# A change to a kernel

A Trainium2 kernel in raw Bass. Each change is traced through the code before it is run; then its result is given, and at the end why.

## The inputs

From the reference program:

~~~python
kernel_name = 'mk_macaron_d2_jaxref_r8_e247c4'
~~~

The reference program's inputs, by name, type and shape:

~~~text
L0_attn_x: float32 [4, 1024, 128]
L0_attn_router_w: float32 [128, 4]
L0_attn_in_w: float32 [4, 128, 772]
L0_attn_conv_w: float32 [4, 512, 4]
L0_attn_conv_b: float32 [4, 512]
L0_attn_dt_bias: float32 [4, 4]
L0_attn_A_log: float32 [4, 4]
L0_attn_D_skip: float32 [4, 4]
L0_attn_norm_w: float32 [4, 256]
L0_attn_out_w: float32 [4, 256, 128]
L0_ffn_w1s: float32 [128, 512]
L0_ffn_w2s: float32 [128, 512]
L0_ffn_w3s: float32 [512, 128]
L0_ffn_W1: float32 [8, 128, 512]
L0_ffn_W2: float32 [8, 128, 512]
L0_ffn_W3: float32 [8, 512, 128]
L0_ffn_Wg: float32 [128, 8]
L1_attn_w_q: float32 [16, 128]
L1_attn_b_q: float32 [16]
L1_attn_w_k: float32 [16, 128]
L1_attn_b_k: float32 [16]
L1_ffn_W1: float32 [8, 128, 512]
L1_ffn_b1: float32 [8, 512]
L1_ffn_W2: float32 [8, 512, 128]
L1_ffn_b2: float32 [8, 128]
L1_ffn_Wg: float32 [128, 8]
L1_ffn_bg: float32 [8]
~~~

## The kernel

This version passes the check below. Parts that the changes do not touch are left out, as marked.

~~~python
import numpy as np
import concourse.bass as bass
from concourse import mybir
from contextlib import ExitStack
F32 = mybir.dt.float32
BF16 = mybir.dt.bfloat16
I32 = mybir.dt.int32
U32 = mybir.dt.uint32
ALU = mybir.AluOpType
ACT = mybir.ActivationFunctionType
AX = mybir.AxisListType
ds = bass.ds
STAGES = ("ffn0", "mamba", "ffn0", "ffn1", "attn", "ffn1")
P = 128
D = 128
BATCH, SEQ = 4, 1024
TOK = BATCH * SEQ
NT = TOK // P
# ... lines 19 to 24 left out
ME, MH = 4, 4
ZW, CW = 256, 512
HD = ZW // MH
MEH = ME * MH
# ... lines 29 to 31 left out
LEAD = 4
class Signal:
    def __init__(self, nc, ctx, name, unit=1, lead=LEAD):
        self.sem = ctx.enter_context(nc.semaphore(name))
        self.unit = unit
        self.base = self.lead = lead * unit
    def at(self, n):
        return n * self.unit + self.base
    def close(self, total):
        self.base += total * self.unit
class Bench:
# ... lines 43 to 51 left out
    def counter(self, name, unit=1, lead=LEAD):
        if name not in self.counters:
            self.counters[name] = Signal(self.nc, self.ctx, name, unit, lead)
            self.new.append(self.counters[name])
        return self.counters[name]
    def settle(self, eng):
        eng.sem_inc(self.counters["settled"].sem, 1)
    def start(self):
        if self.new:
            with self.nc.Block() as block:
                @block.sync
                def _(sp):
                    for s in self.new:
                        if s.lead:
                            sp.sem_inc(s.sem, s.lead)
# ... lines 67 to 87 left out
def rounds(eng, n, lag, ring, step, fetch=None):
    def fixed(t):
        return lambda behind: (t - behind, (t - behind) % ring, (t - behind) // ring) if 0 <= t - behind < n else None
    full = (n - lag) // ring
    for t in range(lag):
        step(fixed(t), lambda behind: fetch(t, 1, behind)[0])
    with eng.Fori(0, full) as i:
        held = {}
        def ahead(q):
            def expert(behind):
                if behind not in held:
                    held[behind] = fetch(i * ring + lag, ring, behind)
                return held[behind][q]
            return expert
        for q in range(ring):
            step(lambda behind: (i * ring + (lag + q - behind), (lag + q - behind) % ring,
                                 i + (lag + q - behind) // ring), ahead(q))
    for t in range(lag + full * ring, n + lag):
        step(fixed(t), lambda behind: fetch(t, 1, behind)[0])
def weave(eng, groups, units, ahead, behind, step):
    def fixed(t):
        return lambda d: divmod(t + d, units) if 0 <= t + d < groups * units else None
    for t in range(-ahead, behind):
        step(fixed(t))
    with eng.Fori(0, groups - 1) as g:
        for u in range(behind, units + behind):
            step(lambda d: (g + (u + d) // units, (u + d) % units))
    for t in range((groups - 1) * units + behind, groups * units + behind):
        step(fixed(t))
def prepare(k, router, nr, loads, keep_rows):
    with ExitStack() as stack:
        back = k.scope(stack)("back", [P, NG, k.pending, GRP, D]) if k.pending else None
        normalised(k, back, router, nr, loads, keep_rows)
def normalised(k, back, router, nr, loads, keep_rows):
    nc = k.nc
    top, x, xn = k.pending, k.x, k.xn
    k.pending = 0
    weights_in = k.counter("weights_in", 16)
    var_ready, rstd_ready, xn_ready = (k.counter(n) for n in ("prep_var_ready", "prep_rstd_ready", "prep_xn_ready"))
    own, pool_own = k.counter("prep_vector_step"), k.counter("prep_pool_step")
    transposed, xt_copied, routed, logits_kept = (
        k.counter(n) for n in ("prep_transposed", "prep_xt_copied", "prep_routed", "prep_logits_kept"))
    stored = k.counter("prep_stored", 16)
# ... lines 131 to 135 left out
    with nc.Block() as block:
        @block.vector
        def _(dve):
            V = nc.vector
            def statistics(g):
                r = g % 2
                take_back(k, dve, g, top, back, returned)
                for j in range(GRP):
                    ins = V.bn_stats(stat[:, r, j, :], x[:, (g * GRP + j) * D:(g * GRP + j + 1) * D])
# ... lines 145 to 149 left out
            def normalise(g):
                r = g % 2
                dve.wait_ge(rstd_ready.sem, rstd_ready.at(g + 1))
                for j in range(GRP):
                    t = g * GRP + j
                    ins = V.tensor_scalar(xn[:, t, :], x[:, t * D:(t + 1) * D],
# ... lines 156 to 173 left out
        def _(sp):
# ... lines 175 to 177 left out
            if keep_rows:
                for g in range(NG):
                    sp.wait_ge(xn_ready.sem, xn_ready.at(g + 1))
                    sp.dma_start(rows[:, g * GRP:(g + 1) * GRP, :], xn[:, g * GRP:(g + 1) * GRP, :]).then_inc(stored.sem, 16)
                sp.wait_ge(stored.sem, stored.at(NG))
# ... lines 183 to 225 left out
    if keep_rows:
        stored.close(NG)
    close_back(k, top, returned)
def back_counters(k):
    k.first_added, k.added = k.counter("back_first_added"), k.counter("back_added")
    return [k.counter(f"back_returned{g}", 16) for g in range(NG)]
def bring_back(k, sp, top, back, returned):
    if not top:
        return
    kept = k.y_rows[0:TOK * top, :].rearrange("(p c t) d -> p c t d", p=P, c=top)
    for g in range(NG):
        for c in range(top):
            sp.dma_start(back[:, g, c], kept[:, c, g * GRP:(g + 1) * GRP, :]).then_inc(returned[g].sem, 16)
def take_back(k, dve, g, top, back, returned):
    if not top:
        return
    V = k.nc.vector
    dve.wait_ge(returned[g].sem, returned[g].at(top))
    if top == 1:
        xg = k.x[:, g * GRP * D:(g + 1) * GRP * D]
# ... lines 246 to 249 left out
    for c in range(top):
        for j in range(GRP):
            t = g * GRP + j
            xt = k.x[:, t * D:(t + 1) * D]
# ... lines 254 to 266 left out
def route(k, top, slots, alone):
    nc = k.nc
    own = k.counter("route_vector_step")
    marks, counted = k.counter("route_marks_ready"), k.counter("route_counted")
    weights, expd = k.counter("route_difference_ready"), k.counter("route_exp_done")
# ... lines 272 to 278 left out
    V = nc.vector
    k.start()
    with nc.Block() as block:
        @block.vector
        def _(dve):
            do = Chain(dve, own)
            logit, eq, sel = L3, r3[4], [r3[0], r3[1]]
            for c in range(top):
                do(V.tensor_reduce(k.best[:, c, :], logit, AX.X, ALU.max))
                do(V.tensor_tensor(eq, logit, bcast(k.best[:, c, :], 2, NE), ALU.is_equal))
                do(V.tensor_tensor(eq, eq, bcast(k.falling[:, :], 1, NT), ALU.mult))
                do(V.tensor_reduce(k.small[:, 0:NT], eq, AX.X, ALU.max))
                do(V.tensor_tensor(sel[c], eq, bcast(k.small[:, 0:NT], 2, NE), ALU.is_equal))
# ... lines 292 to 326 left out
            do(V.tensor_scalar(k.erow[:, 0:slots], k.iota[:, 0:slots], k.e8[:, 1, 1:2], None, ALU.is_ge))
            for e in range(2, NE):
                do(V.scalar_tensor_tensor(k.erow[:, 0:slots], k.iota[:, 0:slots], k.e8[:, 1, e:e + 1],
                                          k.erow[:, 0:slots], ALU.is_ge, ALU.add))
            for shift in range(4):
                do(V.tensor_copy(k.slot_expert[:, shift, shift:shift + slots], k.erow[:, 0:slots]))
            if alone:
                with dve.Fori(0, NB // 2) as i:
                    for r in range(2):
                        place_vector(k, dve, i * 2 + r, r, slots, top)
                place_end(k, dve, NB, slots, top)
            k.route_steps = do.n
        @block.scalar
        def _(act):
            if top == 2:
                act.wait_ge(weights.sem, weights.at(1))
                nc.scalar.activation(k.small[:, 0:NT], k.small[:, 0:NT], ACT.Exp).then_inc(expd.sem, 1)
        @block.tensor
        def _(pe):
            pe.wait_ge(marks.sem, marks.at(1))
            nc.tensor.matmul(ps_rank, k.before[:, :], k.marks[:, :], start=True, stop=True)
            nc.tensor.matmul(ps_cnt, k.ones_bf[:, :], k.marks[:, :], start=True, stop=True).then_inc(counted.sem, 1)
            if alone:
                open_table(k, slots)
                with pe.Fori(0, NB // 2) as i:
                    for r in range(2):
                        place_tensor(k, pe, i * 2 + r, r, slots)
    own.close(k.route_steps)
    marks.close(1)
    counted.close(1)
    if top == 2:
        weights.close(1)
        expd.close(1)
    if alone:
        close_places(k, NB, top)
def place_counters(k):
    k.onehot, k.placed, k.place_own = (k.counter(f"place_{n}") for n in ("onehot_ready", "done", "step"))
def close_places(k, batches, top):
    k.onehot.close(batches)
    k.placed.close(batches)
    k.place_own.close(5 if top == 1 else 8)
def place_vector(k, dve, n, r, slots, top):
    V = k.nc.vector
    dve.wait_ge(k.placed.sem, k.placed.at(n - 1))
    for j in range(GRP):
        t = n * GRP + j
        V.tensor_scalar(k.oh_lane[:, r, j, :], k.iota_bf[:, 0:P], k.lo[:, ds(t, 1)], None, ALU.is_equal)
        V.tensor_scalar(k.oh_slot[:, r, j, 0:slots], k.iota_bf[:, 0:slots], k.hi[:, ds(t, 1)],
                        k.lane[:, top - 1:top], ALU.is_equal, ALU.mult)
        ins = V.tensor_scalar(k.oh_slot[:, r, j, slots:2 * slots], k.iota_bf[:, 0:slots], k.hi[:, ds(t, 1)],
                              k.tile_of[:, ds(t, 1)], ALU.is_equal, ALU.mult)
    ins.then_inc(k.onehot.sem, 1)
def place_end(k, dve, batches, slots, top):
    V, table, own = k.nc.vector, k.ps[:, 6, 0:2 * slots], k.place_own
    do = Chain(dve, own)
# ... lines 382 to 388 stand in the diff
        do(V.tensor_scalar(i, second, float(2 * NT - 1), None, ALU.add))
        do(V.tensor_single_scalar(i, i, NT - 1, ALU.bitwise_and))
        do(V.tensor_copy(tf, i))
        do(V.scalar_tensor_tensor(k.slot_token[:, 0:slots], f, 0.5, tf, ALU.mult, ALU.add))
    do(V.scalar_tensor_tensor(f, second, -1.0, f, ALU.add, ALU.add))
    if top == 1:
        do(V.tensor_scalar(k.slot_token[:, 0:slots], f, 0.0, None, ALU.max))
    do(V.tensor_tensor(k.slot_row[:, 0:slots], f, z, ALU.add))
def open_table(k, slots):
    k.nc.tensor.matmul(k.ps[:, 6, 0:2 * slots], k.ones_bf[:, :], k.zeros_bf[:, 0:2 * slots], start=True,
                       stop=False, skip_group_check=True)
def place_tensor(k, pe, n, r, slots):
    pe.wait_ge(k.onehot.sem, k.onehot.at(n + 1))
    for j in range(GRP):
        ins = k.nc.tensor.matmul(k.ps[:, 6, 0:2 * slots], k.oh_lane[:, r, j, :], k.oh_slot[:, r, j, 0:2 * slots],
                                 start=False, stop=False, skip_group_check=True)
    ins.then_inc(k.placed.sem, 1)
def shared(k, slots):
    nc = k.nc
    place_counters(k)
    up, acted, ready, down_done, added = (k.counter(f"shared_{n}") for n in ("up", "acted", "inner_ready", "down", "added"))
    w12, w3 = k.w12[:, NE, :], k.w3[:, NE]
    h1, h2, py = k.ps[:, 0:2, :], k.ps[:, 2:4, :], k.ps[:, 4:6, :]
    NU = NG * FB
    k.start()
    with nc.Block() as block:
        @block.tensor
        def _(pe):
            def up_block(g, b):
                u, r = g * FB + b, b % 2
                pe.wait_ge(ready.sem, ready.at(u - 1))
                nc.tensor.matmul(h1[:, r, :], w12[:, b * P:(b + 1) * P], k.xnT[:, ds(g * GRP * P, GRP * P)],
                                 start=True, stop=True)
                nc.tensor.matmul(h2[:, r, :], w12[:, FF + b * P:FF + (b + 1) * P],
                                 k.xnT[:, ds(g * GRP * P, GRP * P)], start=True, stop=True).then_inc(up.sem, 1)
            def down_group(g, r):
                pe.wait_ge(ready.sem, ready.at((g + 1) * FB))
                pe.wait_ge(added.sem, added.at(g - 1))
                for j in range(GRP):
                    for b in range(FB):
                        ins = nc.tensor.matmul(py[:, r, j * P:(j + 1) * P], k.inner[:, r, b, j * P:(j + 1) * P],
                                               w3[:, b, :], start=(b == 0), stop=(b == FB - 1))
                ins.then_inc(down_done.sem, 1)
            def up_group(g, r, i):
                for b in range(FB):
                    up_block(g, b)
            def down(g, r, i):
                place_tensor(k, pe, g, r, slots)
                down_group(g, r)
            open_table(k, slots)
            in_turn(pe, NG, up_group, down)
        @block.scalar
        def _(act):
            with act.Fori(0, NG) as g:
                for b in range(FB):
                    u = g * FB + b
                    act.wait_ge(up.sem, up.at(u + 1))
                    act.wait_ge(ready.sem, ready.at(u - 1))
                    nc.scalar.activation(k.gl[:, b % 2, :], h1[:, b % 2, :], ACT.Gelu).then_inc(acted.sem, 1)
        @block.vector
        def _(dve):
            def inner(g, r):
                dve.wait_ge(down_done.sem, down_done.at(g - 1))
                for b in range(FB):
                    u = g * FB + b
                    dve.wait_ge(acted.sem, acted.at(u + 1))
                    nc.vector.tensor_tensor(k.inner[:, r, b, :], k.gl[:, b % 2, :], h2[:, b % 2, :],
                                            ALU.mult).then_inc(ready.sem, 1)
            def add(g, r):
                dve.wait_ge(down_done.sem, down_done.at(g + 1))
                xg = k.x[:, ds(g * GRP * D, GRP * D)]
                nc.vector.scalar_tensor_tensor(xg, py[:, r, :], 0.5, xg, ALU.mult, ALU.add).then_inc(added.sem, 1)
            def ahead(g, r, i):
                inner(g, r)
                place_vector(k, dve, g, r, slots, 1)
            in_turn(dve, NG, ahead, lambda g, r, i: add(g, r))
            place_end(k, dve, NG, slots, 1)
            dve.wait_ge(added.sem, added.at(NG))
    for s in (up, acted, ready):
        s.close(NU)
    down_done.close(NG)
    close_places(k, NG, 1)
    added.close(NG)
def experts(k, top, slots, w_rows=None):
    nc = k.nc
# ... lines 474 to 480 stand in the diff
                                         "act_done", "inner_ready", "down_done", "y_ready"))
    biased = k.counter("slot_biased")
    ps_t, py = k.ps[:, 0:2, 0:P], k.ps[:, 6:8, 0:D]
    h1, h2 = (k.ps[:, 2:4, :], k.ps[:, 4:6, :]) if top == 1 else (k.ps[:, 2:6, :], None)
    UPS = 2 if top == 1 else RING
# ... lines 486 to 492 stand in the diff
            _, held = nc.values_load_multi_w_load_instructions(
                k.slot_expert[0:1, shift, ds(t - behind + shift, count)], engines=(engine,), min_val=0, max_val=NE - 1,
                skip_runtime_bounds_check_because="the table counts the experts whose first slot lies before a slot")
            return held
        return fetch
    k.start()
    with nc.Block() as block:
        @block.gpsimd
        def _(pool):
            def gather(s):
                q = s % AHEAD
                if s >= AHEAD:
                    pool.wait_ge(transposed.sem, transposed.at(s - AHEAD + 1))
# ... lines 506 to 528 stand in the diff
                pe.wait_ge(gathered[q].sem, gathered[q].at(n + 1))
                pe.wait_ge(gT_ready.sem, gT_ready.at(s - 1))
                nc.tensor.transpose(ps_t[:, q % 2, :], k.rows_in[:, q, :], k.ident[:, :]).then_inc(transposed.sem, 1)
            def up(s, q, n):
                r, u = q % 2, q % UPS
                pe.wait_ge(gT_ready.sem, gT_ready.at(s + 1))
                if top == 1:
                    pe.wait_ge(weights_ready.sem, weights_ready.at(s + 1))
                    pe.wait_ge(inner_ready.sem, inner_ready.at(s - 1))
                else:
                    pe.wait_ge(weights_in[q].sem, weights_in[q].at(n + 1))
                    pe.wait_ge(biased.sem, biased.at(s - 3))
                w = k.w_slot[:, r, :] if top == 1 else k.w_slot[:, q % RING, :]
                for b in range(FB):
                    ins = nc.tensor.matmul(h1[:, u, b * P:(b + 1) * P], w[:, b * P:(b + 1) * P],
                                           k.gT[:, r, :], start=True, stop=True)
                if top == 1:
                    for b in range(FB):
                        ins = nc.tensor.matmul(h2[:, u, b * P:(b + 1) * P], w[:, FF + b * P:FF + (b + 1) * P],
                                               k.gT[:, r, :], start=True, stop=True)
                ins.then_inc(up_done.sem, 1)
            def down(s, q, n, e):
                pe.wait_ge(inner_ready.sem, inner_ready.at(s + 1))
                pe.wait_ge(y_ready.sem, y_ready.at(s - 1))
                for b in range(FB):
                    ins = nc.tensor.matmul(py[:, q % 2, :], k.inner_slot[:, q % RING, b * P:(b + 1) * P],
                                           w_dn[:, ds(e * (FB * D) + b * D, D)], start=(b == 0), stop=(b == FB - 1))
                ins.then_inc(down_done.sem, 1)
            def step(at, expert):
                if at(0):
                    turn(*at(0))
                if at(1):
                    up(*at(1))
                if at(3):
                    down(*at(3), expert(3))
            rounds(pe, slots, LAG, AHEAD, step, reader(mybir.EngineType.PE))
        @block.scalar
        def _(act):
            def rows(s, q, n):
                act.wait_ge(transposed.sem, transposed.at(s + 1))
                act.wait_ge(up_done.sem, up_done.at(s - 1))
                nc.scalar.copy(k.gT[:, q % 2, :], ps_t[:, q % 2, :]).then_inc(gT_ready.sem, 1)
            def gelu(s, q, n):
                act.wait_ge(up_done.sem, up_done.at(s + 1))
                act.wait_ge(inner_ready.sem, inner_ready.at(s - 1))
                nc.scalar.activation(k.gl[:, q % 2, :], h1[:, q % 2, :], ACT.Gelu).then_inc(act_done.sem, 1)
            def gelu_or_tanh(s, q, n, e):
                act.wait_ge(biased.sem, biased.at(s + 1))
                act.wait_ge(down_done.sem, down_done.at(s - 3))
                with act.If(e % 2 == 0):
                    nc.scalar.activation(k.inner_slot[:, q, :], k.hb[:, q, :], ACT.Gelu).then_inc(act_done.sem, 1)
                with act.Else():
                    nc.scalar.activation(k.inner_slot[:, q, :], k.hb[:, q, :], ACT.Tanh, scale=0.5).then_inc(act_done.sem, 1)
            def step(at, expert):
                if at(0):
                    rows(*at(0))
                if at(1) and top == 1:
                    gelu(*at(1))
                elif at(1):
                    gelu_or_tanh(*at(1), expert(1))
            nc.scalar.activation(k.spare[:, 1:2], k.zero[:, 0:1], ACT.Gelu)
            rounds(act, slots, LAG, RING, step, reader(mybir.EngineType.Activation))
        @block.vector
        def _(dve):
            V = nc.vector
            def weights(s, q, n, e):
                dve.wait_ge(up_done.sem, up_done.at(s - 1))
                V.tensor_copy(k.w_slot[:, q % 2, 0:wide], w_up[:, ds(e * wide, wide)]).then_inc(weights_ready.sem, 1)
            def gated(s, q, n):
                dve.wait_ge(act_done.sem, act_done.at(s + 1))
                dve.wait_ge(down_done.sem, down_done.at(s - 3))
                V.tensor_tensor(k.inner_slot[:, q, :], k.gl[:, q % 2, :], h2[:, q % 2, :], ALU.mult
                                ).then_inc(inner_ready.sem, 1)
            def bias(s, q, n, e):
                dve.wait_ge(up_done.sem, up_done.at(s + 1))
                V.tensor_tensor(k.hb[:, q, :].rearrange("p (b t) -> p b t", b=FB),
                                h1[:, q, :].rearrange("p (b t) -> p b t", b=FB),
                                bcast(k.b1[:, ds(e * FB, FB)], 2, P), ALU.add).then_inc(biased.sem, 1)
            def silu(s, q, n, e):
                dve.wait_ge(act_done.sem, act_done.at(s + 1))
                dve.wait_ge(inner_ready.sem, inner_ready.at(s))
                with dve.If(e % 2 == 0):
                    dve.sem_inc(inner_ready.sem, 1)
                with dve.Else():
                    V.scalar_tensor_tensor(k.inner_slot[:, q, :], k.inner_slot[:, q, :], 1.0, k.hb[:, q, :],
# ... lines 614 to 624 stand in the diff
                if top == 1:
                    if at(0):
                        weights(*at(0), expert(0))
                    if at(2):
                        gated(*at(2))
                    if at(4):
                        output(*at(4))
                else:
                    if at(1):
                        bias(*at(1), expert(1))
                    if at(2):
# ... lines 636 to 642 stand in the diff
                sp.wait_ge(up_done.sem, up_done.at(s - 3))
                sp.dma_start(k.w_slot[:, q % RING, :], w_rows[ds(e, 1)].rearrange("e d f -> (e d) f")
                             ).then_inc(weights_in[q].sem, 16)
            def step(at, expert):
                if at(0):
# ... lines 648 to 654 stand in the diff
    else:
        biased.close(slots)
    for q in range(AHEAD):
        gathered[q].close((slots - q + AHEAD - 1) // AHEAD)
        if top == 2:
            weights_in[q].close((slots - q + AHEAD - 1) // AHEAD)
    for q in range(RING):
        stored[q].close((slots - q + RING - 1) // RING)
    k.pending = top
def attend(k, w):
    nc = k.nc
    QB = SEQ // P
    SCALE = float(QK) ** -0.5
    w_turned, w_ready = k.counter("attn_w_turned"), k.counter("attn_w_ready")
    projected, qk_ready = k.counter("attn_projected"), k.counter("attn_qk_ready")
    q_ready = k.counter("attn_queries_ready")
    scored, masked, maxed, expd, turned, pt_ready, mixed, added = (
        k.counter(f"attn_{n}") for n in ("scored", "masked", "max_ready", "exp_done", "probs_turned",
                                        "probsT_ready", "mixed", "added"))
    own = k.counter("attn_vector_step")
    with ExitStack() as stack:
        S = k.scope(stack)
        wqk, wT, bqk = S("wqk", [QK, 2, D]), S("wT", [P, 2, QK]), S("bqk", [QK, 2])
        qT, kT = S("qT", [QK, TOK]), S("kT", [QK, TOK])
        q_in = S("q_in", [QK, 2, P])
        v = k.xn
        probs, pT = S("probs", [P, 2, SEQ]), S("pT", [P, 2, SEQ])
        keep, fill = S("keep", [P, P]), S("fill", [P, P])
        top, nmax, total, inv = (S(n, [P, 2]) for n in ("top", "nmax", "total", "inv"))
        loads = [(wqk[:, 0, :], w["L1_attn_w_q"]), (wqk[:, 1, :], w["L1_attn_w_k"]),
                 (bqk[:, 0:1], w["L1_attn_b_q"].unsqueeze(1)), (bqk[:, 1:2], w["L1_attn_b_k"].unsqueeze(1))]
        prepare(k, None, 0, loads, False)
        ps_s = [k.ps[:, 2 * r:2 * r + 2, :].rearrange("p b n -> p (b n)") for r in range(2)]
        ps_t = k.ps[:, 4:6, :].rearrange("p b n -> p (b n)")
        ps_o = k.ps[:, 6:8, 0:D]
        ps_q = k.ps[:, 6:8, :]
        k.start()
        with nc.Block() as block:
            @block.gpsimd
            def _(pool):
                nc.gpsimd.affine_select(out=keep[:, :], in_=k.ones[:, :], compare_op=ALU.is_ge, fill=0.0, base=0,
                                        pattern=[[-1, P]], channel_multiplier=1).then_inc(w_turned.sem, 1)
                pool.wait_ge(w_turned.sem, w_turned.at(1))
                nc.gpsimd.tensor_scalar(fill[:, :], keep[:, :], -1.0, 10000.0 / SCALE, ALU.add, ALU.mult
                                        ).then_inc(w_turned.sem, 1)
            @block.tensor
            def _(pe):
                for i in range(2):
                    ins = nc.tensor.transpose(ps_t[:, i * QK:(i + 1) * QK], wqk[:, i, :], k.ident[0:QK, 0:QK])
                ins.then_inc(w_ready.sem, 1)
# ... lines 705 to 721 left out
        with nc.Block() as block:
            @block.gpsimd
            def _(pool):
# ... lines 725 to 729 left out
                def step(at):
                    if at(1):
                        queries(*at(1))
                weave(pool, BATCH, QB, 1, 2, step)
            @block.tensor
            def _(pe):
# ... lines 736 to 761 left out
                def step(at):
# ... lines 763 to 765 left out
                weave(pe, BATCH, QB, 1, 2, step)
            @block.scalar
            def _(act):
# ... lines 769 to 780 left out
                def step(at):
# ... lines 782 to 784 left out
                weave(act, BATCH, QB, 1, 2, step)
            @block.vector
            def _(dve):
# ... lines 788 to 800 left out
                def add(b, q):
# ... lines 802 to 805 left out
                    xt = k.x[:, ds(n * D, D)]
                    V.scalar_tensor_tensor(xt, ps_o[:, r, :], inv[:, r:r + 1], xt, ALU.mult, ALU.add
                                           ).then_inc(added.sem, 1)
                def step(at):
# ... lines 810 to 812 left out
                weave(dve, BATCH, QB, 1, 2, step)
# ... lines 814 to 821 left out
def mamba(k, w):
    nc = k.nc
    with ExitStack() as stack:
        S = k.scope(stack)
        m = Weights()
        m.win, m.wout, m.nw = S("win", [P, ME, ZW + CW + MH]), S("wout", [P, ME, 2, D]), S("nw", [P, ME * 2])
# ... lines 828 to 855 left out
def mamba_scalars(k, m, S):
# ... lines 857 to 860 left out
    parts_ready, rows_turned, rows_copied = (k.counter(f"scalars_{n}") for n in ("parts_ready", "rows_turned", "rows_copied"))
    consts, own, to_act, acted, a_ready, summed = (
        k.counter(f"scalars_{n}") for n in ("constants", "vector_step", "to_scalar", "scalar_step", "a_ready", "summed"))
# ... lines 864 to 867 left out
    with nc.Block() as block:
        @block.gpsimd
        def _(pool):
            G = nc.gpsimd
            do = Chain(pool, consts)
            do(G.affine_select(out=m.tri[:, :], in_=k.ones[:, :], compare_op=ALU.is_ge, fill=0.0, base=0,
                               pattern=[[1, P]], channel_multiplier=-1))
            do(G.tensor_copy(m.identb[:, :], k.ident[:, :]))
            do(G.memset(m.future[:, :, :], 0.0))
            do(G.affine_select(out=m.future[:, :, :], in_=m.future[:, :, :], compare_op=ALU.is_ge, fill=-1e30,
                               base=0, pattern=[[0, MH], [1, P]], channel_multiplier=-1))
            do(G.memset(m.pickA[:, :, :], 0.0))
            do(G.memset(m.pickQ[:, :, :], 0.0))
            for part in range(3):
                do(G.affine_select(out=m.pickA[:, :, :], in_=m.pickA[:, :, :], compare_op=ALU.not_equal, fill=1.0,
                                   base=-MEH * part, pattern=[[-1, MEH], [0, P]], channel_multiplier=1))
                pq = m.pickQ[:, :, :].rearrange("p e (h l) -> p e h l", h=MH)
                do(G.affine_select(out=pq, in_=pq, compare_op=ALU.not_equal, fill=1.0, base=-MEH * (3 + part),
                                   pattern=[[-MH, ME], [-1, MH], [0, P]], channel_multiplier=1))
            do(G.memset(m.keep[:, :], 1.0))
            do(G.memset(m.keep[:, :].rearrange("p (b g) -> p b g", b=BATCH)[:, :, 0:1], 0.0))
        @block.vector
        def _(dve):
            V = nc.vector
            do = Chain(dve, own)
            def on_scalar(step):
                dve.sem_inc(to_act.sem, 1)
                dve.wait_ge(acted.sem, acted.at(step))
# ... lines 896 to 908 left out
            do(V.tensor_scalar(z0[:, :], av[:, :], 0.0, None, ALU.is_equal))
# ... lines 910 to 934 left out
            dve.sem_inc(parts_ready.sem, 1)
# ... lines 936 to 994 left out
def mamba_groups(k, m, S):
# ... lines 996 to 999 left out
    AHEAD = 7
# ... lines 1001 to 1009 left out
    a = {n: k.counter(f"piece_{n}") for n in names}
    own, xc_ready = k.counter("piece_vector_step"), k.counter("group_xc_ready")
    names = ("x_turned", "cb", "exponent", "XB", "L", "M", "Xw", "y", "s", "carried", "state", "y2", "squared",
             "yT_turned", "yT", "out", "gain", "added")
    b = {n: k.counter(f"unit_{n}") for n in names}
    yown, gown, init = k.counter("unit_y_step"), k.counter("unit_gain_step"), k.counter("group_init")
    bankX, bankL, bankCB, bankY, bankS, bankYT, bankP, bankZ = (k.ps[:, i, :] for i in range(8))
    bankO = bankYT[:, ZW:ZW + D]
# ... lines 1018 to 1023 left out
    with nc.Block() as block:
        @block.tensor
        def _(pe):
# ... lines 1027 to 1088 left out
            def step(at):
                for stage, d in ((project, AHEAD), (open_unit, 1), (turn_unit, -1), (mix_unit, 0), (out_unit, -1)):
# ... lines 1091 to 1093 left out
            weave(pe, NG, NU, AHEAD, 1, step)
        @block.scalar
        def _(act):
# ... lines 1097 to 1133 left out
            def step(at):
                for stage, d in ((copy_piece, AHEAD), (open_unit, 1), (close_unit, -1), (tanh_piece, AHEAD - 1)):
# ... lines 1136 to 1138 left out
            weave(act, NG, NU, AHEAD, 1, step)
        @block.vector
        def _(dve):
# ... lines 1142 to 1184 left out
            def add(g, u):
# ... lines 1186 to 1189 left out
                xt = k.x[:, ds((g * GRP + j) * D, D)]
                inc(V.scalar_tensor_tensor(xt, bankO, gain[:, r:r + 1], xt, ALU.mult, ALU.add), b["added"])
            def step(at):
                for stage, d in ((convolve, AHEAD - 1), (gate_piece, AHEAD), (matrices, 1), (gated, 0), (add, -1)):
# ... lines 1194 to 1198 left out
            weave(dve, NG, NU, AHEAD, 1, step)
        @block.gpsimd
        def _(pool):
            G = nc.gpsimd
            def weigh(g, u):
# ... lines 1204 to 1208 left out
                inc(G.tensor_tensor(heads(Xw[:, r, :]), heads(XB[:, r, 0:ZW]),
                                    bcast(m.wst[:, ds((g * GRP + j) * MEH + e * MH, MH)], 2, HD), ALU.mult), b["Xw"])
            def carry(g, u):
                e, j = u // GRP, u % GRP
                n, r = g * NU + u, u % 2
                wait(pool, b["state"], n)
                k.settle(pool)
                inc(G.tensor_tensor(heads(carried[:, r, :]), heads(state[:, e, :]),
                                    bcast(m.cd[:, ds((g * GRP + j) * MEH + e * MH, MH)], 2, HD), ALU.mult), b["carried"])
            def normalise(g, u):
                e, j = u // GRP, u % GRP
                n, r = g * NU + u, u % 2
                wait(pool, b["squared"], n + 1)
                wait(pool, b["added"], n - 1)
                inc(G.tensor_tensor(rs[:, r:r + 1], ss[:, r:r + 1], k.eps[:, 0:1], ALU.add), gown)
                wait(pool, gown, n * 2 + 1)
                inc(G.tensor_tensor(rs[:, r:r + 1], rs[:, r:r + 1], k.minus_half[:, 0:1], ALU.pow), gown)
                wait(pool, gown, n * 2 + 2)
                k.settle(pool)
                inc(G.tensor_tensor(gain[:, r:r + 1], rs[:, r:r + 1], m.rout[:, ds((g * GRP + j) * ME + e, 1)],
                                    ALU.mult), b["gain"])
            def silu_piece(g, u):
                e, blk, r = u // GRP, u % GRP, u % 2
                n = g * NU + u
                wait(pool, a["tanh"], n + 1)
                inc(G.tensor_tensor(th[:, r, :], th[:, r, :], cv[:, blk, :], ALU.mult), a["half_silu"])
                wait(pool, a["half_silu"], n + 1)
                inc(G.tensor_tensor(xbc[:, e, blk, :], th[:, r, :], cv[:, blk, :], ALU.add), a["silu"])
            def step(at):
                for stage, d in ((carry, 0), (weigh, 1), (normalise, -1), (silu_piece, AHEAD - 2)):
                    if at(d):
                        stage(*at(d))
            wait(pool, init, 1)
            weave(pool, NG, NU, AHEAD, 1, step)
    for s in a.values():
        s.close(NG * NU)
    own.close(NG * NU * 4)
    xc_ready.close(NG)
    for s in b.values():
        s.close(NG * NU)
    yown.close(NG * NU * 2)
    gown.close(NG * NU * 2)
    init.close(1)
def setup(k, w):
    nc = k.nc
    k.counter("settled")
    loads, made, own = k.counter("setup_loads", 16), k.counter("setup_made"), k.counter("setup_step")
    S = k.sb
    k.x, k.xnT = S("x", [P, NT * D]), S("xnT", [P, TOK])
    k.xn = S("xn", [P, NT, D])
    k.stat, k.mv, k.rstd = S("stat", [P, 2, GRP, 6]), S("mv", [P, 2, GRP, 2]), S("rstd", [P, 2, GRP])
# ... lines 1260 to 1266 stand in the diff
    k.rt = [S(f"rt{i}", [P, NE * NT]) for i in range(5)]
    k.best, k.small, k.gate = S("best", [P, 2, NT]), S("small", [P, 2 * NT]), S("gate", [P, 2, NT])
    k.marks = S("marks", [P, NE * NT], BF16)
    k.n_int, k.e8 = S("n_int", [P, NE], I32), S("e8", [P, 3, NE])
    k.posf, k.pos, k.hi_int = S("posf", [P, 2 * NT]), S("pos", [P, 2 * NT], U32), S("hi_int", [P, SLOTS2 + 1], I32)
    k.hi, k.lo, k.erow = S("hi", [P, 2 * NT]), S("lo", [P, 2 * NT]), S("erow", [P, SLOTS2])
    k.slot_expert, k.slot_token = S("slot_expert", [P, 4, SLOTS2 + 5], I32), S("slot_token", [P, SLOTS2], U32)
    k.slot_row = S("slot_row", [P, SLOTS2], U32)
    k.oh_lane, k.oh_slot = S("oh_lane", [P, 2, GRP, P], BF16), S("oh_slot", [P, 2, GRP, 2 * SLOTS2], BF16)
    k.iota_bf = S("iota_bf", [P, P], BF16)
# ... lines 1277 to 1283 stand in the diff
        (k.wg1[:, :], w["L1_ffn_Wg"]),
        (k.bg[:, :], w["L1_ffn_bg"].unsqueeze(0).to_broadcast([P, NE])),
        (k.mw[:, 0:ME], w["L0_attn_router_w"]),
        (k.mw[:, ME:NM].rearrange("p (e h) -> p e h", e=ME), w["L0_attn_in_w"].rearrange("e d n -> d e n")[:, :, ZW + CW:]),
    ]
    k.start()
    with nc.Block() as block:
        @block.sync
        def _(sp):
            for dst, src in copies:
                sp.dma_start(dst, src, allow_slow_non_contiguous=True).then_inc(loads.sem, 16)
            sp.wait_ge(loads.sem, loads.at(len(copies)))
        @block.gpsimd
        def _(pool):
            G = nc.gpsimd
            do = Chain(pool, made)
            do(G.memset(k.ones[:, :], 1.0))
            do(G.affine_select(out=k.ident[:, :], in_=k.ones[:, :], compare_op=ALU.is_equal, fill=0.0, base=0,
                               pattern=[[1, P]], channel_multiplier=-1))
            do(G.affine_select(out=k.before[:, :], in_=k.ones[:, :], compare_op=ALU.is_gt, fill=0.0, base=0,
                               pattern=[[1, P]], channel_multiplier=-1))
            do(G.memset(k.zero[:, :], 0.0))
            do(G.memset(k.minus_half[:, :], -0.5))
            do(G.memset(k.eps[:, :], EPS))
            do(G.iota(k.iota[:, :], pattern=[[1, P]], base=0, channel_multiplier=0, allow_small_or_imprecise_dtypes=True))
            do(G.tensor_copy(k.iota_bf[:, :], k.iota[:, :]))
# ... lines 1310 to 1315 stand in the diff
        def _(dve):
            V = nc.vector
            do = Chain(dve, own)
            do(V.memset(k.ones_bf[:, :], 1.0))
            do(V.memset(k.zeros_bf[:, :], 0.0))
            do(V.memset(k.carry[:, :], 1.0))
            do(V.memset(k.carry[:, :].rearrange("p (e t) -> p e t", e=NE)[:, :, 0:1], 0.0))
def store(k, S, out):
    nc = k.nc
    top = k.pending
    returned = back_counters(k)
    back = S("back", [P, NG, top, GRP, D])
    out_stored = k.counter("output_stored", 16)
    by_group = out.rearrange("b t d -> (b t) d").rearrange("(g j p) d -> p g j d", p=P, j=GRP)
    k.start()
    with nc.Block() as block:
        @block.vector
        def _(dve):
            for g in range(NG):
                take_back(k, dve, g, top, back, returned)
        @block.sync
        def _(sp):
            bring_back(k, sp, top, back, returned)
            for g in range(NG):
                sp.wait_ge(k.added.sem, k.added.at(g + 1))
# ... lines 1341 to 1347 stand in the diff
    with ExitStack() as ctx:
        k = Bench(nc, ctx)
        setup(k, w)
        for stage in STAGES:
            {"ffn0": ffn0, "ffn1": ffn1, "attn": attend, "mamba": mamba}[stage](k, w)
        with ExitStack() as stack:
            store(k, k.scope(stack), out)
def ffn0(k, w):
    with ExitStack() as stack:
        S = k.scope(stack)
        k.w12, k.w3 = S("w12", [P, NE + 1, 2 * FF]), S("w3", [P, NE + 1, FB, D])
        k.gl, k.inner = S("gl", [P, 2, GRP * P]), S("inner", [P, 2, FB, GRP * P])
        k.rows_in, k.gT, k.w_slot = S("rows_in", [P, 8, D]), S("gT", [P, 2, P]), S("w_slot", [P, 2, 2 * FF])
        k.inner_slot, k.y = S("inner_slot", [P, 4, FF]), S("y", [P, 4, D])
        loads = [
            (k.w12[:, NE, 0:FF], w["L0_ffn_w1s"]),
            (k.w12[:, NE, FF:2 * FF], w["L0_ffn_w2s"]),
            (k.w3[:, NE], w["L0_ffn_w3s"].rearrange("(b p) d -> p b d", p=P)),
            (k.w12[:, 0:NE, 0:FF], w["L0_ffn_W1"].rearrange("e d f -> d e f")),
            (k.w12[:, 0:NE, FF:2 * FF], w["L0_ffn_W2"].rearrange("e d f -> d e f")),
            (k.w3[:, 0:NE].rearrange("p e b d -> p (e b) d"), w["L0_ffn_W3"].rearrange("e (b p) d -> p (e b) d", p=P)),
        ]
        prepare(k, k.wg0[:, :], NE, loads, True)
        route(k, 1, SLOTS1, False)
        shared(k, SLOTS1)
        experts(k, 1, SLOTS1)
def ffn1(k, w):
    nc = k.nc
    done = k.counter("router_biased")
    with ExitStack() as stack:
        S = k.scope(stack)
        k.w2 = S("w2", [P, NE, FB, D])
        k.b1, k.b2 = S("b1", [P, NE * FB]), S("b2", [P, NE * D])
        k.rows_in, k.gT, k.w_slot = S("rows_in", [P, 8, D]), S("gT", [P, 2, P]), S("w_slot", [P, 4, FF])
        k.inner_slot, k.hb, k.y = S("inner_slot", [P, 4, FF]), S("hb", [P, 4, FF]), S("y", [P, 4, D])
        loads = [
            (k.b2[:, :], w["L1_ffn_b2"].rearrange("e d -> (e d)").unsqueeze(0).to_broadcast([P, NE * D])),
            (k.w2[:, :].rearrange("p e b d -> p (e b) d"), w["L1_ffn_W2"].rearrange("e (b p) d -> p (e b) d", p=P)),
            (k.b1[:, :], w["L1_ffn_b1"].rearrange("e (b p) -> p (e b)", p=P)),
        ]
        prepare(k, k.wg1[:, :], NE, loads, True)
        k.start()
        with nc.Block() as block:
            @block.vector
            def _(dve):
                l3 = k.logits[:, 0:NT * NE].rearrange("p (t e) -> p t e", e=NE)
                nc.vector.tensor_tensor(l3, l3, bcast(k.bg[:, :], 1, NT), ALU.add).then_inc(done.sem, 1)
                for e in range(1, NE, 2):
                    nc.vector.tensor_scalar(k.w2[:, e], k.w2[:, e], 0.5, None, ALU.mult).then_inc(done.sem, 1)
                dve.wait_ge(done.sem, done.at(1 + NE // 2))
        done.close(1 + NE // 2)
        route(k, 2, SLOTS2, True)
        experts(k, 2, SLOTS2, w["L1_ffn_W1"])
# ... lines 1401 to 1404 left out
def kernel(**inputs):
# ... lines 1406 to 1411 left out
    for name in _INS:
        a = _np.ascontiguousarray(inputs[name])
        arrays[f"in_{name}"] = a
        w[name] = nc.dram_tensor(f"in_{name}", a.shape, _mybir.dt.from_np(a.dtype), kind="ExternalInput").ap()
    out = nc.dram_tensor("out_x", (BATCH, SEQ, D), _mybir.dt.float32, kind="ExternalOutput").ap()
# ... lines 1417 to 1419 left out
~~~

## The check

Each version is built for the chip and then run in the instruction-level simulator with its race detector on. The run must end, and the outputs must be finite and agree with the reference within bounds. A version can fail by a data race, a semaphore race, a deadlock, NaN or inf, wrong values, a read of memory that it has not written, or a refusal by the build. The simulator fills memory that was never written with NaN and refuses most reads of bytes that still belong to an earlier tile.

## Change 1, to the kernel above

~~~diff
--- before.py
+++ after.py
@@ -382,7 +382,7 @@
     first, second = table[:, 0:slots], table[:, slots:2 * slots]
     f, z = k.erow[:, 0:slots], k.rt[4][:, 0:slots]
     dve.wait_ge(k.placed.sem, k.placed.at(batches))
-    do(V.tensor_scalar(z, second, 0.0, NOBODY, ALU.is_equal, ALU.mult))
+    do(V.scalar_tensor_tensor(z, second, 0.0, k.nobody[:, top - 1, 0:slots], ALU.is_equal, ALU.mult))
     do(V.tensor_copy(f, first))
     if top == 2:
         i, tf = k.hi_int[:, 0:slots], k.rt[3][:, 0:slots]
@@ -474,7 +474,6 @@
     RING, LAG, AHEAD = 4, 4, 8
     gathered = [k.counter(f"slot_gathered{r}", 16, lead=0) for r in range(AHEAD)]
     stored = [k.counter(f"slot_stored{r}", 16, lead=0) for r in range(RING)]
-    y_freed = k.counter("slot_y_freed")
     weights_in = [k.counter(f"slot_weights_in{r}", 16, lead=0) for r in range(AHEAD)]
     weights_ready, transposed, gT_ready, up_done, act_done, inner_ready, down_done, y_ready = (
         k.counter(f"slot_{n}") for n in ("weights_ready", "transposed", "gT_ready", "up_done",
@@ -486,7 +485,7 @@
     wide = 2 * FF
     w_up = k.w12[:, :, :].rearrange("p e n -> p (e n)") if top == 1 else None
     w_dn = (k.w3 if top == 1 else k.w2)[:, :, :, :].rearrange("p e b d -> p (e b d)")
-    kept = k.y_rows[0:TOK * top, :]
+    kept = k.y_rows[:, :]
     def reader(engine):
         def fetch(t, count, behind):
             shift = behind % 4
@@ -506,23 +505,17 @@
                 nc.gpsimd.indirect_dma_start(k.rows_in[:, q, :], None, k.xn_rows[:, :],
                                              bass.IndirectOffsetOnAxis(ap=k.slot_token[:, s:s + 1], axis=0)
                                              ).then_inc(gathered[q].sem, 16)
-            def free(s):
-                pool.wait_ge(stored[s % RING].sem, stored[s % RING].at(s // RING + 1))
-                pool.sem_inc(y_freed.sem, 1)
             def scatter(s):
                 pool.wait_ge(y_ready.sem, y_ready.at(s + 1))
                 nc.gpsimd.indirect_dma_start(kept, bass.IndirectOffsetOnAxis(ap=k.slot_row[:, s:s + 1], axis=0),
-                                             k.y[:, s % RING, :], None, bounds_check=TOK * top - 1, oob_is_err=False
-                                             ).then_inc(stored[s % RING].sem, 16)
+                                             k.y[:, s % RING, :], None).then_inc(stored[s % RING].sem, 16)
             for t in range(slots + AHEAD):
                 if t < slots:
                     gather(t)
                 if t >= AHEAD:
                     scatter(t - AHEAD)
-                if t >= AHEAD + 2:
-                    free(t - AHEAD - 2)
-            free(slots - 2)
-            free(slots - 1)
+            for q in range(RING):
+                pool.wait_ge(stored[q].sem, stored[q].at((slots - q + RING - 1) // RING))
         @block.tensor
         def _(pe):
             def turn(s, q, n):
@@ -614,11 +607,13 @@
                                            ALU.add, ALU.mult).then_inc(inner_ready.sem, 1)
             def output(s, q, n):
                 dve.wait_ge(down_done.sem, down_done.at(s + 1))
-                dve.wait_ge(y_freed.sem, y_freed.at(s - 3))
+                if not isinstance(n, int) or n:
+                    dve.wait_ge(stored[q].sem, stored[q].at(n))
                 V.tensor_copy(k.y[:, q, :], py[:, q % 2, :]).then_inc(y_ready.sem, 1)
             def output_biased(s, q, n, e):
                 dve.wait_ge(down_done.sem, down_done.at(s + 1))
-                dve.wait_ge(y_freed.sem, y_freed.at(s - 3))
+                if not isinstance(n, int) or n:
+                    dve.wait_ge(stored[q].sem, stored[q].at(n))
                 V.tensor_tensor(k.y[:, q, :], py[:, q % 2, :], k.b2[:, ds(e * D, D)], ALU.add
                                 ).then_inc(y_ready.sem, 1)
             def step(at, expert):
@@ -636,7 +631,7 @@
                         silu(*at(2), expert(2))
                     if at(4):
                         output_biased(*at(4), expert(4))
-            rounds(dve, slots, LAG, RING, step, reader(mybir.EngineType.DVE))
+            rounds(dve, slots, AHEAD, RING, step, reader(mybir.EngineType.DVE))
         @block.sync
         def _(sp):
             def weights(s, q, n, e):
@@ -648,7 +643,7 @@
                     weights(*at(0), expert(0))
             if top == 2:
                 rounds(sp, slots, LAG, AHEAD, step, reader(mybir.EngineType.SP))
-    for s in (y_freed, transposed, gT_ready, up_done, act_done, inner_ready, down_done, y_ready):
+    for s in (transposed, gT_ready, up_done, act_done, inner_ready, down_done, y_ready):
         s.close(slots)
     if top == 1:
         weights_ready.close(slots)
@@ -1260,7 +1255,7 @@
     k.logits = S("logits", [P, NT * NM])
     k.ident, k.ones, k.zero = S("ident", [P, P]), S("ones", [P, P]), S("zero", [P, 1])
     k.ones_bf, k.zeros_bf, k.before = S("ones_bf", [P, P], BF16), S("zeros_bf", [P, 2 * SLOTS2], BF16), S("before", [P, P], BF16)
-    k.iota, k.lane, k.tile_of = S("iota", [P, P]), S("lane", [P, 2]), S("tile_of", [P, 2 * NT])
+    k.nobody, k.iota, k.lane, k.tile_of = S("nobody", [P, 2, SLOTS2]), S("iota", [P, P]), S("lane", [P, 2]), S("tile_of", [P, 2 * NT])
     k.falling, k.carry, k.minus_half = S("falling", [P, NE]), S("carry", [P, NE * NT]), S("minus_half", [P, GRP])
     k.mw = S("mw", [P, NM])
     k.spare, k.eps = S("spare", [P, 4]), S("eps", [P, GRP])
@@ -1277,7 +1272,7 @@
     k.wg0, k.wg1, k.bg = S("wg0", [P, NE]), S("wg1", [P, NE]), S("bg", [P, NE])
     k.ps = k.ctx.enter_context(nc.psum_tensor("ps", [P, 8, 512], F32))
     k.xn_rows = nc.dram_tensor("xn_rows", [TOK, D], F32, kind="Internal").ap()
-    k.y_rows = nc.dram_tensor("y_rows", [2 * TOK, D], F32, kind="Internal").ap()
+    k.y_rows = nc.dram_tensor("y_rows", [2 * TOK + SLOTS2 * P, D], F32, kind="Internal").ap()
     copies = [
         (k.x[:, :].rearrange("p (t d) -> p t d", t=NT), w["L0_attn_x"].rearrange("b (t p) d -> p (b t) d", p=P)),
         (k.wg0[:, :], w["L0_ffn_Wg"]),
@@ -1310,6 +1305,8 @@
             for top in (1, 2):
                 do(G.iota(k.lane[:, top - 1:top], pattern=[[1, 1]], base=0, channel_multiplier=NT * top,
                           allow_small_or_imprecise_dtypes=True))
+                do(G.iota(k.nobody[:, top - 1, :], pattern=[[P, SLOTS2]], base=TOK * top + 1, channel_multiplier=1,
+                          allow_small_or_imprecise_dtypes=True))
             do(G.iota(k.tile_of[:, :], pattern=[[1, 2 * NT]], base=1, channel_multiplier=0, allow_small_or_imprecise_dtypes=True))
             do(G.iota(k.falling[:, :], pattern=[[-1, NE]], base=NE, channel_multiplier=0, allow_small_or_imprecise_dtypes=True))
         @block.vector
@@ -1341,7 +1338,6 @@
                 sp.dma_start(by_group[:, g], k.x[:, g * GRP * D:(g + 1) * GRP * D].rearrange("p (j d) -> p j d", j=GRP)
                              ).then_inc(out_stored.sem, 16)
             sp.wait_ge(out_stored.sem, out_stored.at(NG))
-NOBODY = 65536.0
 SLOTS1 = (TOK + NE * (P - 1)) // P
 SLOTS2 = (2 * TOK + NE * (P - 1)) // P
 def macaron(nc, w, out):
~~~

### Trace

1. The hunks in diff order.
 - `place_end`: z now comes from `scalar_tensor_tensor` with `k.nobody[:, top - 1, 0:slots]` instead of the constant `NOBODY`.
 - `experts` head: counter `slot_y_freed` goes.
 - `kept` becomes all of `k.y_rows`.
 - Pool: `free` and its waits go, the scatter loses `bounds_check`, and a closing loop waits on `stored`.
 - Vector `output` and `output_biased`: the wait moves from `y_freed` to `stored[q].at(n)`, skipped for integer n = 0.
 - Vector `rounds`: lag 4 becomes `AHEAD` = 8, ring stays 4.
 - Close list: `y_freed` dropped.
 - `setup`: tile `nobody` [P, 2, SLOTS2], a longer `y_rows`, and two iotas on Pool.
 - The constant `NOBODY` is deleted.

2. Operand legality in `place_end`. `second` is `table[:, slots:2 * slots]` in PSUM bank 6. The new operand is fp32 in SBUF, the scalar is an immediate, and z is `k.rt[4]` in SBUF. The Trainium skill's PSUM page allows a VectorE instruction one tensor input from PSUM, and exactly one is used here. The argument order (out, in0, scalar, in1, op0, op1) matches the neighbouring `V.scalar_tensor_tensor(f, second, -1.0, f, ALU.add, ALU.add)`. The instruction count is still z, f, f, max, row = 5 for top 1, and 8 for top 2, which agrees with `k.place_own.close(5 if top == 1 else 8)`.

3. Who writes `nobody`? Pool in `setup`, through `do(G.iota(k.nobody[:, top - 1, :], pattern=[[P, SLOTS2]], base=TOK * top + 1, channel_multiplier=1, ...))`, for top 1 and 2, all SLOTS2 columns. It stands between `lane` and `tile_of`, inside the Chain, with `falling` after it. The first read comes in `shared`, many Blocks later. The body of Chain is left out. No printed wait on `setup_made` names a fixed count that two more steps would shift. The tile costs 2 * SLOTS2 * 4 bytes per partition, well under 1 KiB for any likely NE; the SBUF total cannot be formed from the printed lines.

4. Do the padding rows land inside `y_rows`? The line setting NE is left out; take 8 as an illustration: SLOTS1 = (4096 + 1016)//128 = 39 and SLOTS2 = 9208//128 = 71. An empty lane has first = 0 and second = 0. Then f = 0 - 1 + 0 = -1, z = TOK*top + 1 + 128*s + p, and the row is TOK*top + 128*s + p. For top 2 the largest is 8192 + 128*70 + 127 = 17279, and the tensor has 8192 + 71*128 = 17280 rows. For top 1 it is 4096 + 38*128 + 127 = 9087. In general, the bound 2*TOK + SLOTS2*P covers either case. For top 1 `max` writes `slot_token`, not f, so f is still -1 when the row is formed. An occupied lane has second >= 1, hence z = 0 and its old row. All values are far below 2^24, exact in fp32. Missing bounds checking therefore loses nothing.

5. Could two lanes write one row? The DMA page warns that a repeated scatter index keeps one writer's data. Padding rows are a different 128*s + p for each lane, and start at TOK*top, above every real row of that stage. Across stages, top 1 padding rows 4096 and up coincide with later real rows of top 2. The end of the Pool stream waits for all stores, and `bring_back` reads only `k.y_rows[0:TOK * top, :]`, so the earlier padding is never read back, and top 2 rewrites its 8192 rows before reading them. Padding data is finite too: an empty lane gathers token 0 (top 1) or, for top 2, (0 + 63) & 31 = 31 plus 0, valid rows both.

6. Trips of the Vector loop with lag 8, ring 4, n = 39. Prologue t = 0..7: output has s = t - 4, so s = 0..3 with n = 0, and no wait. The Fori has full = 31//4 = 7 trips. At i = 0, q = 0 the lambda for behind 4 gives s = 4, slot 0, and n = i + (8 + 0 - 4)//4 = 1. A middle trip, i = 3, q = 2: s = 12 + 6 = 18, slot 2, n = 4; 18 = 4*4 + 2 agrees. The tail runs t = 36..46; output covers s = 32..38 and the last four steps find nothing to output. No s is skipped or repeated. Had the lag stayed 4, the first looped n would have been i itself; with 8 it begins at 1.

7. Expert loads with the new lag. `fetch(i * ring + lag, ring, behind)` reads from i*4 + 8 - behind + shift in row `shift`, which holds the experts moved right by shift. That is entry i*4 + 8 - behind, the s of q = 0. Correct for behind 0, 1, 2 and 4. More unrolled steps mean more register loads; register allocation is not printed.

8. Does `stored[q].at(n)` protect `k.y`? Slot q is overwritten for s = 4n + q; the scatters already issued from it are n, each worth 16, lead 0. The wait is base + 16n, exactly all of them. Example: s = 18 waits for base + 64 on `stored[2]`, from scatters 2, 6, 10 and 14. The DMA page says only the full 16 shows landed data, and that two DMAs in flight on one semaphore can confuse a wait. Can scatter 18 be in flight already? It waits `y_ready.at(19)`, raised by the very copy behind this Vector wait. So one DMA per semaphore is in flight, and no partial increments mix.

9. Removed waits. `free` gave Pool its completion waits, which now sit in Vector (for reuse) and in the closing loop. That loop waits `(slots - q + 3)//4`: for 39, slots 0..2 give 10 and slot 3 gives 9, summing to 39 and equal to the `close` arguments. The skipped wait at n = 0 of a later stage is safe with this loop: Pool has seen every earlier store land before its stream ends. Up to four scatters can now be in flight, on four semaphores, to disjoint rows.

10. Deadlock? Vector at s = 18 needs scatter 14, which Pool issues at t = 22 after `gather(22)`, which waits for `transposed.at(15)`, slot 14 turned. y of slot 14 exists, so that turn is done. Before it stand only scatters 0..13, whose y is ready. `gather` waits only on PE's transposes, and PE's turn 14 needs only gathers and the row copies of earlier slots. PE `down` needs `y_ready.at(s - 1)`, two slots back. No cycle forms.

11. Leftovers: `NOBODY` and `y_freed` appear in no other printed line; the left-out lines cannot be checked.

12. Weighing. No failure was found. The riskiest new access is Vector's rewrite of `k.y[:, q, :]` while a scatter could still be reading it; `dve.wait_ge(stored[q].sem, stored[q].at(n))`, with n counted right from the loop's first trip by lag 8, closes it. The unbounded scatter is closed by `2 * TOK + SLOTS2 * P`. What remains is unseen space and register limits. The version is expected to pass.

Verdict before the run: it passes the check (chance of passing: 88 in 100).

### Result

The version passed the check. It also gave the right result on a Trainium2 chip.

## Why change 1 passed

A near version failed with a data race:

~~~text
RaceCondition: Single-core race (core 0)
WRITE(y_rows) without proper synchronization with prior op WRITE(y_rows) that updates slot_stored3 to 144, but this WRITE only waited on slot_stored3 >= 128. Both are SDMA packets (numbered per (queue, engine) ring, over the whole run, in the order their producers registered them): prior is packet #74 on SWDGE queue 0 (qPoolDynamic) engine 6; current is packet #75 on SWDGE queue 0 (qPoolDynamic) engine 6: same ring (engine 6), but no packet from #74 up to (not including) #75 carries DMB or WB, and a bit on the later packet itself orders nothing before it. Remedy: DMB or WB on the earlier packe [cut]
[cut]
~~~

From that version to this one:

~~~diff
--- before.py
+++ after.py
@@ -383,5 +383,5 @@
     f, z = k.erow[:, 0:slots], k.rt[4][:, 0:slots]
     dve.wait_ge(k.placed.sem, k.placed.at(batches))
-    do(V.tensor_scalar(z, second, 0.0, k.nobody[:, top - 1:top], ALU.is_equal, ALU.mult))
+    do(V.scalar_tensor_tensor(z, second, 0.0, k.nobody[:, top - 1, 0:slots], ALU.is_equal, ALU.mult))
     do(V.tensor_copy(f, first))
     if top == 2:
@@ -1256,5 +1256,5 @@
     k.ident, k.ones, k.zero = S("ident", [P, P]), S("ones", [P, P]), S("zero", [P, 1])
     k.ones_bf, k.zeros_bf, k.before = S("ones_bf", [P, P], BF16), S("zeros_bf", [P, 2 * SLOTS2], BF16), S("before", [P, P], BF16)
-    k.nobody, k.iota, k.lane, k.tile_of = S("nobody", [P, 2]), S("iota", [P, P]), S("lane", [P, 2]), S("tile_of", [P, 2 * NT])
+    k.nobody, k.iota, k.lane, k.tile_of = S("nobody", [P, 2, SLOTS2]), S("iota", [P, P]), S("lane", [P, 2]), S("tile_of", [P, 2 * NT])
     k.falling, k.carry, k.minus_half = S("falling", [P, NE]), S("carry", [P, NE * NT]), S("minus_half", [P, GRP])
     k.mw = S("mw", [P, NM])
@@ -1273,5 +1273,5 @@
     k.ps = k.ctx.enter_context(nc.psum_tensor("ps", [P, 8, 512], F32))
     k.xn_rows = nc.dram_tensor("xn_rows", [TOK, D], F32, kind="Internal").ap()
-    k.y_rows = nc.dram_tensor("y_rows", [2 * TOK + P, D], F32, kind="Internal").ap()
+    k.y_rows = nc.dram_tensor("y_rows", [2 * TOK + SLOTS2 * P, D], F32, kind="Internal").ap()
     copies = [
         (k.x[:, :].rearrange("p (t d) -> p t d", t=NT), w["L0_attn_x"].rearrange("b (t p) d -> p (b t) d", p=P)),
@@ -1306,5 +1306,5 @@
                 do(G.iota(k.lane[:, top - 1:top], pattern=[[1, 1]], base=0, channel_multiplier=NT * top,
                           allow_small_or_imprecise_dtypes=True))
-                do(G.iota(k.nobody[:, top - 1:top], pattern=[[1, 1]], base=TOK * top + 1, channel_multiplier=1,
+                do(G.iota(k.nobody[:, top - 1, :], pattern=[[P, SLOTS2]], base=TOK * top + 1, channel_multiplier=1,
                           allow_small_or_imprecise_dtypes=True))
             do(G.iota(k.tile_of[:, :], pattern=[[1, 2 * NT]], base=1, channel_multiplier=0, allow_small_or_imprecise_dtypes=True))
~~~

The change drops `bounds_check=TOK * top - 1, oob_is_err=False`, so empty lanes now really write to `y_rows`. It also drops the `free` waits that Pool made between scatters. What keeps the writes apart is `pattern=[[P, SLOTS2]], base=TOK * top + 1, channel_multiplier=1`. With f = -1 in an empty lane, its row is TOK*top + 128*s + p, different for every slot s and lane p, and `2 * TOK + SLOTS2 * P` rows hold them all.

The near version had one value per lane (`k.nobody[:, top - 1:top]`), so the empty lane p of every slot wrote row TOK*top + p. Up to four scatters can be in flight. The message shows it: a write of `y_rows` that raises `slot_stored3` to 144, its ninth 16, was followed by another that had waited only for 128. With base 0 the earlier is scatter 35; the later is likely one of 36 to 38, which inherits 128 from the Vector wait before the copy for slot 35.

The deciding rule is in the message and the Trainium skill's DMA page: two DMAs' writes of the same bytes on the same engine and ring are not ordered by the ring; a wait on the full semaphore count orders them. The extra rows remove the overlap, so no order is needed.

The trace in hindsight. Steps 4, 5 and 9 decide it: padding rows "a different 128*s + p for each lane", and up to four scatters "to disjoint rows". Step 5 argues from repeated indices within one scatter, while the near version broke between two scatters; step 9 covers that. Step 12 ranks the reuse of `k.y` first, although the near failure was in `y_rows`. Recounted: 17279 below 17280 rows, 9087 for top 1, 10+10+10+9 = 39, and base + 64 for slot 18 all hold. NE = 8 in step 4 was an illustration, since its line is left out; Chain's body and the space totals were unseen too. The result settles the doubts over space and register loads.

To carry over. When a change removes a scatter's bounds check and the waits between scatters, work out the row each padding lane writes in every slot: scatters in flight together need disjoint rows, or something that orders them, such as a wait on the full completion count.
